# A change to a kernel

A Trainium2 kernel in raw Bass. Each change is traced through the code before it is run; then its result is given, and at the end why.

## The inputs

From the reference program:

~~~python
kernel_name = 'mk_xattn_ffn_d1_seqx_r4_77ce2e'
~~~

The reference program's inputs, by name, type and shape:

~~~text
x: float32 [16, 128, 512]
ctx_1024: float32 [16, 128, 256]
L0_xattn_Wq: float32 [512, 512]
L0_xattn_bq: float32 [512]
L0_xattn_Wk: float32 [256, 512]
L0_xattn_bk: float32 [512]
L0_xattn_Wv: float32 [256, 512]
L0_xattn_bv: float32 [512]
L0_xattn_Wkv_dca: float32 [256, 1024]
L0_xattn_bkv_dca: float32 [1024]
L0_xattn_qn_w: float32 [32]
L0_xattn_qn_b: float32 [32]
L0_xattn_kn_w: float32 [32]
L0_xattn_kn_b: float32 [32]
L0_xattn_kn_dca_w: float32 [32]
L0_xattn_kn_dca_b: float32 [32]
L0_xattn_Wo: float32 [512, 512]
L0_xattn_bo: float32 [512]
L0_ffn_kernel: float32 [512, 512]
L0_ffn_bias: float32 [512]
~~~

## The kernel

This version passes the check below. Parts that the changes do not touch are left out, as marked.

~~~python
from contextlib import ExitStack
import numpy as np
import concourse.bass as bass
from concourse import mybir
FP32 = mybir.dt.float32
FP32R = mybir.dt.float32r
FP16 = mybir.dt.float16
BF16 = mybir.dt.bfloat16
I32 = mybir.dt.int32
ALU = mybir.AluOpType
ACT = mybir.ActivationFunctionType
AX = mybir.AxisListType
class Batch:
    def __init__(self, const, reg=None):
        self.const, self.reg = const, reg
        self.parity = const % 2
    def back(self, n):
        return Batch(self.const - n, self.reg)
    def has(self, n):
        return self.reg is not None or self.const >= n
# ... lines 21 to 28 left out
class Signal:
    def __init__(self, sem, per_batch=1, step=1):
        self.sem, self.n, self.step = sem, per_batch, step
    def of(self, batch, k=None):
        k = self.n if k is None else k
        return self.sem, batch.scaled(self.n * self.step, k * self.step)
class ParitySignal:
    def __init__(self, sems, step=16):
        self.sems, self.step = sems, step
    def sem(self, batch):
        return self.sems[batch.parity]
    def of(self, batch):
        return self.sems[batch.parity], self.step * (batch.const // 2 + 1)
def xattn_ffn(nc, x, ctx, Wq, bq, Wk, bk, Wv, bv, Wkv_dca, bkv_dca, qn_w, qn_b, kn_w, kn_b,
              kn_dca_w, kn_dca_b, Wo, bo, ffn_kernel, ffn_bias, out, dca_scratch, stack_scratch):
    B, T, D = x.shape
# ... lines 45 to 47 left out
    H = 16
    HD = D // H
    P = 128
    XC, YC = D // P, CD // P
    G = 4
    HG = H // G
# ... lines 54 to 58 left out
    ROUND = 1.5 * 2.0 ** 23
    EXPONENT = 0x7F800000
    with ExitStack() as stack:
        def sb(name, shape, dt=FP32):
            return stack.enter_context(nc.sbuf_tensor(name, shape, dt))
        def signal(name, per_batch=1, step=1):
            return Signal(stack.enter_context(nc.semaphore(name)), per_batch, step)
        def parity_signal(name, step=16):
            return ParitySignal([stack.enter_context(nc.semaphore(f"{name}{p}")) for p in range(2)], step)
        bank = [stack.enter_context(nc.psum_tensor(f"bank{i}", [P, 512], FP32)) for i in range(8)]
        ident = sb("ident", [P, P])
# ... lines 70 to 78 left out
        wo_hi, wo_lo = sb("wo_hi", [P, XC, D], FP32R), sb("wo_lo", [P, XC, D], FP32R)
# ... lines 80 to 85 left out
        norm_rows = sb("norm_rows", [1, 6, HD, HG])
# ... lines 87 to 102 left out
        fk_scale = sb("fk_scale", [P, D])
# ... lines 104 to 118 left out
        q_t, k_t, f_z, f_y = (spent[0][:, i] for i in range(4))
        q_sq, k_sq, q_n, k_n = (spent[1][:, i] for i in range(4))
        f_cent, f_rnd, f_yr, f_u = (spent[2][:, i] for i in range(4))
# ... lines 122 to 125 left out
        ctx_out = ctx_flat.rearrange("p (h d) -> p h d", d=HD)
        x1 = spent[3]
        fk_abs = prob_store[:, 0]
        x_plus = y_dca[:].rearrange("p j n -> p (j n)")
# ... lines 130 to 135 left out
        q_hi, q_lo = sb("q_hi", [P, XC, P], FP16), sb("q_lo", [P, XC, P], FP16)
        k_hi, k_lo = sb("k_hi", [P, XC, P], FP16), sb("k_lo", [P, XC, P], FP16)
        q_stack = sb("q_stack", [P, 2, HG, XC, P], FP16)
        k_stack = sb("k_stack", [P, 2, HG, XC, P], FP16)
# ... lines 140 to 142 left out
        rden = sb("rden", [P, 2, HG, 2])
        seg_out = sb("seg_out", [P, 2, HG, 2, HD])
        cT_hi, cT_lo = sb("cT_hi", [P, XC, P], FP32R), sb("cT_lo", [P, XC, P], FP32R)
        f_stat, f_mv, f_small = sb("f_stat", [P, 6]), sb("f_mv", [P, 2]), sb("f_small", [P, 16])
        f_int = sb("f_int", [P, D], BF16)
# ... lines 148 to 177 left out
        kstack_in, qstack_in = parity_signal("kstack_in", 32), parity_signal("qstack_in", 64)
# ... lines 179 to 185 left out
        kraw_ready, qraw_ready, vaug_ready = signal("kraw_ready"), signal("qraw_ready"), signal("vaug_ready")
# ... lines 187 to 192 left out
        qn_ready, kn_ready = signal("qn_ready"), signal("kn_ready")
        qhi_ready, khi_ready = signal("qhi_ready"), signal("khi_ready")
        qlo_ready, klo_ready = signal("qlo_ready"), signal("klo_ready")
        dcacols_ready = signal("dcacols_ready", 2)
        qhi_put, qlo_put, k_put = signal("qhi_put", 1, 16), signal("qlo_put", 1, 16), signal("k_put", 2, 16)
# ... lines 198 to 204 left out
        ctx_ready = signal("ctx_ready", G)
        cT_ready, chi_ready, clo_ready = signal("cT_ready"), signal("chi_ready"), signal("clo_ready")
        attn_ready, x1_ready = signal("attn_ready"), signal("x1_ready")
        ln2_steps = signal("ln2_steps", 8)
        fcent_ready, frnd_ready, fint_ready = signal("fcent_ready"), signal("frnd_ready"), signal("fint_ready")
        fT_ready, fintT_ready, ffn_ready = signal("fT_ready"), signal("fintT_ready"), signal("ffn_ready")
        z_ready, zs_ready = signal("z_ready"), signal("zs_ready")
# ... lines 212 to 218 stand in the diff
            return wkv_raw[:, n].rearrange("p c (h s d) -> p c h s d", s=2, d=HD)[:, :, :, 0]
        def value_heads(n):
            return wkv_raw[:, n].rearrange("p c (h s d) -> p c h s d", s=2, d=HD)[:, :, :, 1]
        def stages(t, reg=None):
            found = []
            for ahead in (3, 2, 1, 0, -1, -2):
                c = t + ahead
                found.append(Batch(c, reg) if reg is not None or 0 <= c < B else None)
            return found
        def run(engine, step, setup=None):
            setup = setup or {}
            for t in range(-3, B + 2):
# ... lines 231 to 234 left out
        def _(sp):
# ... lines 236 to 261 left out
            def flat(t):
                return t.rearrange("p c n -> p (c n)")
            def store(E):
                sp.wait_ge(*result_ready.of(E))
                sp.dma_start(out[E.index()], result).then_inc(stored.sem, 16)
            def step(L, A, N, Bt, C, D):
# ... lines 268 to 273 left out
                if N is not None:
                    put = stack_scratch[N.parity]
                    pair = put.rearrange("w s (d g) n -> w (s d) (g n)", g=HG)
                    k_to, q_to = rows(k_stack[:, N.parity]), rows(q_stack[:, N.parity])
                    if N.has(2):
                        sp.wait_ge(*kstack_in.of(N.back(2)))
                        sp.wait_ge(*qstack_in.of(N.back(2)))
                    sp.wait_ge(*khi_ready.of(N))
                    sp.wait_ge(*dcacols_ready.of(N))
                    sp.dma_start(put[0, 0], flat(k_hi[:])).then_inc(k_put.sem, 16)
                    sp.wait_ge(*klo_ready.of(N))
                    sp.dma_start(put[0, 1], flat(k_lo[:])).then_inc(k_put.sem, 16)
                    sp.wait_ge(*qhi_ready.of(N))
                    sp.dma_start(put[1, 0], flat(q_hi[:])).then_inc(qhi_put.sem, 16)
                    sp.wait_ge(*qlo_ready.of(N))
                    sp.dma_start(put[1, 1], flat(q_lo[:])).then_inc(qlo_put.sem, 16)
# ... lines 290 to 292 left out
                    for copy in range(2):
                        sp.dma_start(k_to[2 * HD * copy:2 * HD * (copy + 1)], pair[0]).then_inc(kstack_in.sem(N), 16)
                    for part in range(2):
                        sp.wait_ge(*(qhi_put, qlo_put)[part].of(N))
                        for slot in (2 * part, 2 * part + 1):
                            sp.dma_start(q_to[HD * slot:HD * (slot + 1)], pair[1, HD * part:HD * (part + 1)]
                                         ).then_inc(qstack_in.sem(N), 16)
# ... lines 300 to 317 left out
            store(Batch(B - 1))
            sp.wait_ge(stored.sem, 16 * B)
        @block.gpsimd
        def _(pool):
            g = nc.gpsimd
            idents = (ident, ident16, identb)
# ... lines 324 to 339 left out
            g.memset(minus_round[:], -ROUND).then_inc(tiles_made.sem, 1)
# ... lines 341 to 345 left out
            def setup_rows():
# ... lines 347 to 357 left out
                g.tensor_copy(norm_rows[:], norm_w[0:1].unsqueeze(3).to_broadcast([1, 6, HD, HG])
                              ).then_inc(rows_made.sem, 1)
            def low_values():
                pool.wait_ge(wvhi_ready.sem, 2)
                for n in range(2):
                    g.tensor_tensor(value_half(wv_lo[:], n), value_heads(n), value_half(wv_hi[:].bitcast(FP32), n),
                                    ALU.subtract).then_inc(wvlo_ready.sem, 1)
            def step(L, A, N, Bt, C, D):
                def centred():
                    if C is not None:
                        if C.first():
                            pool.wait_ge(ffn_quantised.sem, 2)
                            pool.wait_ge(wolo_ready.sem, 1)
                            pool.wait_ge(outb_ready.sem, 1)
# ... lines 372 to 377 stand in the diff
                                        ).then_inc(fcent_ready.sem, 1)
                def low(lo, n, hi, n_ready, hi_ready, put, done, keys):
                    pool.wait_ge(*n_ready.of(N))
                    pool.wait_ge(*hi_ready.of(N))
                    if N.has(1):
                        pool.wait_ge(*put.of(N.back(1)))
                    g.tensor_tensor(lo[:, :, 0:keys], blocks(n)[:, :, 0:keys], hi[:, :, 0:keys], ALU.subtract
                                    ).then_inc(done.sem, 1)
# ... lines 386 to 391 left out
                def combine(gr):
                    pool.wait_ge(*seg_ready.of(Bt, gr + 1))
                    if Bt.has(1):
                        pool.wait_ge(*cT_ready.of(Bt.back(1)))
                    g.tensor_tensor(ctx_out[:, HG * gr:HG * (gr + 1)], seg_out[:, gr % 2, :, 0], seg_out[:, gr % 2, :, 1],
# ... lines 397 to 403 stand in the diff
                    g.tensor_tensor(f_z, f_z, fk_scale[:], ALU.mult).then_inc(zs_ready.sem, 1)
                if N is not None:
                    if N.first():
                        for j in range(2):
# ... lines 408 to 410 left out
                            g.tensor_tensor(kdca_lo[:, :, toks], blocks(dca_n[:, j]), kdca_hi[:, :, toks], ALU.subtract
                                            ).then_inc(dcalo_ready.sem, 1)
                        pool.wait_ge(dcalo_ready.sem, 2)
                        dca_columns()
                    else:
# ... lines 416 to 428 stand in the diff
                    g.tensor_scalar(f_rnd, f_cent, f_small[:, 8:9], ROUND, ALU.mult, ALU.add
                                    ).then_inc(frnd_ready.sem, 1)
                if Bt is not None:
                    if Bt.first():
                        pool.wait_ge(out_bias_ready.sem, 1)
                    pool.wait_ge(*xres_loaded.of(Bt))
                    if Bt.has(1):
                        pool.wait_ge(*x1_ready.of(Bt.back(1)))
                    g.tensor_tensor(x_plus, x_res[Bt.parity], out_bias[:], ALU.add).then_inc(xplus_ready.sem, 1)
# ... lines 438 to 441 left out
                if L is not None:
# ... lines 443 to 451 left out
                    g.tensor_scalar(x_norm[:, p], x_in[:, p], x_small[:, 0:1], x_small[:, 2:3], ALU.add, ALU.mult
# ... lines 453 to 458 left out
        def _(act):
            s = nc.scalar
            def copy(dst, src):
                return s.activation(dst, src, ACT.Copy)
# ... lines 463 to 480 left out
            def setup_keys():
                for n in range(2):
                    act.wait_ge(wkv_centred.sem, n + 1)
                    copy(value_half(wk_hi[:], n), key_heads(n)).then_inc(wkhi_ready.sem, 1)
            def setup_transposed():
                act.wait_ge(ydcaT_ready.sem, 1)
                copy(y_dcaT[:].rearrange("p j c n -> p (j c n)"), bank[7][:, :]).then_inc(ydcaT_copied.sem, 1)
            def setup_weights():
                for half in range(2):
                    act.wait_ge(wq_centred.sem, half + 1)
                    part = slice(XC // 2 * half, XC // 2 * (half + 1))
                    copy(wq_hi[:, part], wq_raw[:, part]).then_inc(wqhi_ready.sem, 1)
                for n in range(2):
                    act.wait_ge(wkv_in.sem, 16 * 2)
                    copy(value_half(wv_hi[:], n), value_heads(n)).then_inc(wvhi_ready.sem, 1)
            def setup_squares():
                for j in range(2):
                    act.wait_ge(kvdca_ready.sem, j + 1)
                    copy(kv_dca[:, j, 0], bank[4 + j][:, :]).then_inc(kvdca_copied.sem, 1)
                act.wait_ge(kvdca_copied.sem, 2)
                s.activation(dca_sq[:], kv_dca[:, :, 0], ACT.Square).then_inc(dcasq_ready.sem, 1)
            def setup_values():
                for j in range(2):
                    act.wait_ge(kvdca_ready.sem, j + 3)
                    copy(kv_dca[:, j, 1], bank[7 - j][:, :]).then_inc(kvdca_copied.sem, 1)
# ... lines 506 to 510 left out
            def setup_wo():
                act.wait_ge(wo_in.sem, 16)
                copy(wo_hi[:], wo_raw[:]).then_inc(wohi_ready.sem, 1)
# ... lines 514 to 522 left out
            def setup_ffn():
                act.wait_ge(fwide_ready.sem, 1)
                copy(fk_scale[:], bank[6][:, :]).then_inc(fkscale_ready.sem, 1)
                copy(fk_inv[:], bank[7][:, :]).then_inc(fkscale_ready.sem, 1)
            def step(L, A, N, Bt, C, D):
                def rsqrt(ln_at, exp_at, src, sig_in, ln_sig, exp_sig, batch, k):
                    act.wait_ge(*sig_in.of(batch, k))
                    s.activation(ln_at, src, ACT.Ln).then_inc(ln_sig.sem, 1)
                    act.wait_ge(*ln_sig.of(batch))
                    s.activation(exp_at, ln_at, ACT.Exp, scale=-0.5).then_inc(exp_sig.sem, 1)
                def flat(t):
                    return t.rearrange("p c n -> p (c n)")
                def expo(gr):
# ... lines 536 to 542 left out
                    s.activation(flat(probs[:, gr % 2]), bank[4 + gr % 2][:, :], ACT.Exp,
# ... lines 544 to 554 left out
                def high(hi, n, n_ready, keys, put, done):
# ... lines 556 to 558 left out
                    copy(hi[:, :, 0:keys], n.rearrange("p (c n) -> p c n", n=P)[:, :, 0:keys]).then_inc(done.sem, 1)
                if N is not None:
# ... lines 561 to 564 left out
                    copy(v_aug[0:MAIN, N.parity, :, 0:HD],
                         bank[3][0:MAIN, :].rearrange("p (h d) -> p h d", d=HD)).then_inc(vaug_ready.sem, 1)
                if A is not None:
# ... lines 568 to 570 left out
                    copy(flat(yT_hi[:]), bank[1][:, 0:CD]).then_inc(yhi_ready.sem, 1)
# ... lines 572 to 576 left out
                    copy(flat(xT_hi[:]), bank[0][:, :]).then_inc(xhi_ready.sem, 1)
                    if A.first():
                        setup_weights()
                if N is not None:
# ... lines 581 to 583 left out
                    normed(qT_ready, 2, P, 0, q_n, qn_ready, qlo_ready)
                    high(k_hi, k_n, kn_ready, MAIN, k_put, khi_ready)
                if Bt is not None:
# ... lines 587 to 589 left out
                    copy(maxT[:], bank[1][:, :].bitcast(BF16)[:, 0:P]).then_inc(maxT_ready.sem, 1)
                if N is not None:
                    high(q_hi, q_n, qn_ready, P, qhi_put, qhi_ready)
                    if N.first():
                        setup_wo()
                if A is not None:
# ... lines 596 to 598 left out
                    copy(k_raw[0:MAIN, A.parity], bank[3][0:MAIN, :]).then_inc(kraw_ready.sem, 1)
# ... lines 600 to 604 left out
                if A is not None:
# ... lines 606 to 608 left out
                    copy(q_raw[:, A.parity], bank[2][:, :]).then_inc(qraw_ready.sem, 1)
                if N is not None and N.first():
                    setup_values()
                if A is not None:
                    act.wait_ge(*kraw_ready.of(A))
                    if A.first():
                        act.wait_ge(wklo_ready.sem, 2)
                        act.wait_ge(wvlo_ready.sem, 2)
                    if A.has(1):
                        act.wait_ge(*kss_ready.of(A.back(1)))
# ... lines 619 to 625 stand in the diff
                    s.activation(f_int[:], f_rnd, ACT.Identity, bias=minus_round[:, 0:1]).then_inc(fint_ready.sem, 1)
                if Bt is not None:
                    expo(3)
                if C is not None:
                    act.wait_ge(*fT_ready.of(C))
                    if C.has(1):
                        act.wait_ge(*ffn_ready.of(C.back(1)))
                    copy(flat(f_intT[:]), bank[1][:, :].bitcast(BF16)[:, 0:P * XC]).then_inc(fintT_ready.sem, 1)
                if A is not None:
                    act.wait_ge(*qraw_ready.of(A))
                    if A.has(1):
                        act.wait_ge(*qss_ready.of(A.back(1)))
# ... lines 638 to 655 stand in the diff
                    copy(flat(cT_hi[:]), bank[6][:, :]).then_inc(chi_ready.sem, 1)
            run(act, step, {-2: setup_keys, -1: setup_heads})
        @block.vector
        def _(dve):
# ... lines 660 to 667 left out
            def by_head(ap):
                return ap.rearrange("p (c g d) -> p c g d", g=HG, d=HD)
            def head_inner(ap):
                return ap.rearrange("p (c d g) -> p c g d", g=HG, d=HD)
            def wide(ap):
                return ap.rearrange("p (c g) -> p c g", g=HG).unsqueeze(3).to_broadcast([ap.shape[0], XC, HG, HD])
            def centre(heads, means, done, parts=1):
                link(v.tensor_reduce(means, heads, AX.X, ALU.add))
                link(v.tensor_scalar(means, means, 1.0 / HD, None, ALU.mult))
                each = heads.shape[1] // parts
                for part in range(parts):
                    at = slice(each * part, each * (part + 1))
                    v.tensor_tensor(heads[:, at], heads[:, at],
                                    means[:, at].unsqueeze(3).to_broadcast([P, each, heads.shape[2], HD]),
                                    ALU.subtract).then_inc(done.sem, 1)
            def low_keys(n):
                dve.wait_ge(wkhi_ready.sem, n + 1)
                v.tensor_tensor(value_half(wk_lo[:], n), key_heads(n), value_half(wk_hi[:].bitcast(FP32), n),
                                ALU.subtract).then_inc(wklo_ready.sem, 1)
            def low_queries():
                for half in range(2):
                    dve.wait_ge(wqhi_ready.sem, half + 1)
                    part = slice(XC // 2 * half, XC // 2 * (half + 1))
                    v.tensor_tensor(wq_lo[:, part], wq_raw[:, part], wq_hi[:, part].bitcast(FP32), ALU.subtract
                                    ).then_inc(wqlo_ready.sem, 1)
            def low_output():
                dve.wait_ge(wohi_ready.sem, 1)
                v.tensor_tensor(wo_lo[:], wo_raw[:], wo_hi[:].bitcast(FP32), ALU.subtract).then_inc(wolo_ready.sem, 1)
            def setup_biases():
                dve.wait_ge(biases_in.sem, 64)
                link(v.tensor_reduce(bias_mean[:], bias_heads[:], AX.X, ALU.add))
                link(v.tensor_scalar(bias_mean[:], bias_mean[:], 1.0 / HD, None, ALU.mult))
                link(v.tensor_scalar(bias_heads[:], bias_heads[:], bias_mean[:, 0:1], None, ALU.subtract))
                for part in range(3):
                    cast = v.tensor_copy(bias_parts[:, part], bias_heads[:])
                    if part < 2:
                        link(cast)
                        link(v.tensor_tensor(bias_heads[:], bias_heads[:], bias_parts[:, part], ALU.subtract))
                    else:
                        cast.then_inc(bias_parted.sem, 1)
            def setup_norms():
                dve.wait_ge(norms_in.sem, 16 * 6)
                for n in range(3):
                    link(v.tensor_reduce(bound[:, 0:2], norm_w[:, 2 * n:2 * n + 2], AX.X, ALU.max,
                                         apply_absolute_value=True))
                    link(v.scalar_tensor_tensor(top[:, n:n + 1], bound[:, 0:1], float(HD) ** 0.5, bound[:, 1:2],
                                                ALU.mult, ALU.add))
# ... lines 715 to 718 left out
                link(v.tensor_tensor(exp_scale[:], pow2[:, 0:1].bitcast(FP32), pow2[:, 1:2].bitcast(FP32), ALU.mult))
                v.tensor_scalar(exp_scale[:], exp_scale[:], SCALE, None, ALU.mult).then_inc(pow2_ready.sem, 1)
# ... lines 721 to 734 left out
            def setup_squares():
                dve.wait_ge(dcasq_ready.sem, 1)
                link(v.tensor_reduce(dca_ss[:], dca_sq[:].rearrange("p j (h d) -> p j h d", d=HD), AX.X, ALU.add))
                v.tensor_scalar(dca_small[:, 0], dca_ss[:], 1.0 / HD, HEAD_EPS, ALU.mult, ALU.add
                                ).then_inc(dcass_ready.sem, 1)
            def setup_affine():
                dve.wait_ge(gcols_ready.sem, 1)
                v.tensor_scalar(affine[:, 0:2], bank[6][:, 0:2], pow2_inv[:, 0:1], None, ALU.mult
                                ).then_inc(affine_ready.sem, 1)
                v.tensor_scalar(affine[:, 2:6], bank[6][:, 2:6], pow2_inv[:, 1:2], None, ALU.mult
                                ).then_inc(affine_ready.sem, 1)
                link(v.tensor_copy(bv_cols[:], bank[6][:, 8:8 + 2 * XC]))
                v.tensor_tensor(bv_sum[:], bv_cols[:, 0:XC], bv_cols[:, XC:2 * XC], ALU.add
                                ).then_inc(bv_sum_ready.sem, 1)
            def setup_dca():
# ... lines 750 to 753 left out
                for j in range(2):
                    v.tensor_tensor(head_inner(dca_t[:, j]), by_head(kv_dca[:, j, 0]), wide(dca_small[:, 5, j]), ALU.mult
# ... lines 756 to 760 left out
            def setup_maxima():
                dve.wait_ge(fkT_ready.sem, 1)
                link(v.tensor_reduce(fk_cols[:, 0], bank[7][:, :].rearrange("p (c n) -> p c n", n=P), AX.X, ALU.max))
                link(v.tensor_scalar(fk_cols[:, 0], fk_cols[:, 0], TINY, 1.0 / QMAX, ALU.max, ALU.mult))
                v.reciprocal(fk_cols[:, 1], fk_cols[:, 0]).then_inc(fcols_ready.sem, 1)
            def setup_output():
                dve.wait_ge(outb_ready.sem, 1)
                dve.wait_ge(bo_in.sem, 16)
                v.tensor_tensor(out_bias[:], bank[7][:, :], bo_row[:], ALU.add).then_inc(out_bias_ready.sem, 1)
            def setup_ffn():
                dve.wait_ge(fb_in.sem, 16)
                link(v.tensor_reduce(fb_stat[:, 0:1], fb_row[:], AX.X, ALU.max, apply_absolute_value=True))
                link(v.tensor_scalar(fb_stat[:, 1:2], fb_stat[:, 0:1], TINY, 1.0 / QMAX, ALU.max, ALU.mult))
                link(v.reciprocal(fb_stat[:, 2:3], fb_stat[:, 1:2]))
                link(v.tensor_scalar(fb_row[:], fb_row[:], fb_stat[:, 2:3], ROUND, ALU.mult, ALU.add))
                v.tensor_scalar(fb_row[:], fb_row[:], ROUND, fb_stat[:, 1:2], ALU.subtract, ALU.mult
# ... lines 777 to 779 left out
                link(v.tensor_tensor(fk_raw[:], fk_raw[:], inverse, ALU.mult))
                v.tensor_scalar(fk_int[:], fk_raw[:], ROUND, ROUND, ALU.add, ALU.subtract
                                ).then_inc(ffn_quantised.sem, 1)
            def chain(batch, steps, k, ins):
                ins.then_inc(steps.sem, 1)
                dve.wait_ge(*steps.of(batch, k))
            def newton(k, a, guess, out_at):
                if k == 1:
                    return v.scalar_tensor_tensor(out_at, guess, -0.5, a, ALU.mult, ALU.mult)
                if k == 2:
                    return v.tensor_tensor(out_at, a, guess, ALU.mult)
                return v.scalar_tensor_tensor(out_at, a, 1.5, guess, ALU.add, ALU.mult)
            def row_scale(b):
                return f_small[:, 12 + 2 * b.parity:13 + 2 * b.parity]
            def finish(E):
                dve.wait_ge(*u_ready.of(E))
                if E.has(1):
                    dve.wait_ge(*stored.of(E.back(1)))
                v.scalar_tensor_tensor(result, f_u, row_scale(E), x1[:, E.const % 4], ALU.mult, ALU.add
                                       ).then_inc(result_ready.sem, 1)
            def step(L, A, N, Bt, C, D):
                def maxima(gr):
# ... lines 802 to 806 left out
                    for seg, lo, hi in ((0, 0, MAIN), (1, MAIN, P)):
                        v.tensor_reduce(neg_max[:, HG * gr:HG * (gr + 1), seg], s4[:, :, lo:hi], AX.X, ALU.max,
                                        negate=True).then_inc(max_ready.sem, 1)
                def normalise(gr):
                    dve.wait_ge(*pv_ready.of(Bt, gr + 1))
                    pv = bank[6 + gr % 2][:, 0:HG * VW].rearrange("p (h n) -> p h n", n=VW)
                    v.reciprocal(rden[:, gr % 2], pv[:, :, 2 * HD:VW]).then_inc(rden_ready.sem, 1)
                    dve.wait_ge(*rden_ready.of(Bt, gr + 1))
                    if gr >= 2:
                        dve.wait_ge(*ctx_ready.of(Bt, gr - 1))
                    elif Bt.has(1):
                        dve.wait_ge(*ctx_ready.of(Bt.back(1), gr + 3))
                    v.tensor_tensor(seg_out[:, gr % 2], pv[:, :, 0:2 * HD].rearrange("p h (s d) -> p h s d", d=HD),
                                    rden[:, gr % 2].unsqueeze(3).to_broadcast([P, HG, 2, HD]), ALU.mult
                                    ).then_inc(seg_ready.sem, 1)
                def flat(t):
                    return t.rearrange("p c n -> p (c n)")
                def low_part(lo, hi, src, hi_ready, lo_used, batch, done):
                    dve.wait_ge(*hi_ready.of(batch))
                    if batch.has(1):
                        dve.wait_ge(*lo_used.of(batch.back(1)))
                    v.tensor_tensor(flat(lo[:]), src, flat(hi[:]).bitcast(FP32), ALU.subtract).then_inc(done.sem, 1)
                def sum_squares(n, rows, sq, sq_ready, done):
# ... lines 830 to 834 left out
                    v.tensor_reduce(qk_ss[0:rows, n], grouped(sq[0:rows]), AX.X, ALU.add).then_inc(done.sem, 1)
                if N is not None:
                    dve.wait_ge(*qss_ready.of(N))
                    dve.wait_ge(*kss_ready.of(N))
                    if N.has(1):
                        dve.wait_ge(*qt_ready.of(N.back(1)))
# ... lines 841 to 848 stand in the diff
                    dve.wait_ge(*head_exp.of(N))
                    newton(1, qk_small[:, 0], qk_small[:, 2], qk_small[:, 3]).then_inc(head_steps.sem, 1)
                    dve.wait_ge(*head_steps.of(N, 2))
                    newton(2, qk_small[:, 3], qk_small[:, 2], qk_small[:, 4]).then_inc(head_steps.sem, 1)
# ... lines 853 to 857 left out
                    v.tensor_tensor(head_inner(k_t[0:MAIN]), by_head(k_raw[0:MAIN, N.parity]),
                                    wide(qk_small[0:MAIN, 5, 1]), ALU.mult).then_inc(kt_ready.sem, 1)
                    if N.has(1):
                        dve.wait_ge(*qT_ready.of(N.back(1)))
                    v.tensor_tensor(head_inner(q_t), by_head(q_raw[:, N.parity]), wide(qk_small[:, 5, 0]), ALU.mult
# ... lines 863 to 870 left out
                if Bt is not None:
# ... lines 872 to 874 left out
                    v.tensor_copy(max_parts[:, 0:2 * H], flat(neg_max[:])).then_inc(maxhi_ready.sem, 1)
                    dve.wait_ge(*maxhi_ready.of(Bt))
                    v.tensor_tensor(max_parts[:, 2 * H:4 * H], flat(neg_max[:]), max_parts[:, 0:2 * H], ALU.subtract
# ... lines 878 to 880 left out
                if C is not None:
                    if C.first():
                        dve.wait_ge(ffn_quantised.sem, 2)
                        dve.wait_ge(fkscale_ready.sem, 1)
                    dve.wait_ge(*attn_ready.of(C))
# ... lines 886 to 892 stand in the diff
                        dve.wait_ge(*z_ready.of(C.back(1)))
                    v.bn_stats(f_stat[:], x1[:, C.const % 4]).then_inc(ln2_steps.sem, 1)
                if C is not None:
                    dve.wait_ge(*ln2_steps.of(C, 1))
# ... lines 897 to 902 stand in the diff
                        dve.wait_ge(*yrnd_ready.of(D.back(1)))
                    v.tensor_tensor_reduce(f_y, f_z, fb_row[:], 1.0, TINY, ALU.add, ALU.max, f_small[:, 11:12]
                                           ).then_inc(yscale_steps.sem, 1)
                if D is not None:
                    dve.wait_ge(*yscale_steps.of(D, 1))
                    v.tensor_scalar(row_scale(D), f_small[:, 11:12], 1.0 / QMAX, None, ALU.mult
                                    ).then_inc(yscale_steps.sem, 1)
                if L is not None:
                    dve.wait_ge(*x_loaded.of(L))
                    if L.has(1):
                        dve.wait_ge(*xn_ready.of(L.back(1)))
                    v.bn_stats(x_stat[:], x_in[:, L.parity]).then_inc(ln1_steps.sem, 1)
# ... lines 915 to 930 stand in the diff
                                    ).then_inc(ln2_steps.sem, 1)
                    dve.wait_ge(*ln2_steps.of(C, 5))
                    v.tensor_scalar(f_small[:, 9:10], f_small[:, 7:8], TINY, 1.0 / QMAX, ALU.max, ALU.mult
# ... lines 934 to 939 stand in the diff
                    v.tensor_scalar(x_small[:, 0:1], x_mv[:, 0:1], -1.0, None, ALU.mult).then_inc(ln1_steps.sem, 1)
                    v.tensor_scalar(x_small[:, 1:2], x_mv[:, 1:2], LN_EPS, None, ALU.add).then_inc(ln1_steps.sem, 1)
                if C is not None:
                    dve.wait_ge(*ln2_rstd.of(C))
                    v.tensor_tensor(f_small[:, 10:11], f_small[:, 9:10], f_small[:, 6:7], ALU.mult
# ... lines 945 to 954 stand in the diff
                        setup_squares()
                    sum_squares(1, MAIN, k_sq, ksq_ready, kss_ready)
# ... lines 957 to 962 stand in the diff
                    sum_squares(0, P, q_sq, qsq_ready, qss_ready)
# ... lines 964 to 969 stand in the diff
        def _(pe):
            mm, tr = nc.tensor.matmul, nc.tensor.transpose
            def split_product(dst, xT_h, xT_l, w_h, w_l, chunks, bias, m):
                first = chunks[0] == 0
                end = xT_h.shape[1] - 1
                for c in chunks:
                    for a, w in ((xT_h, w_h), (xT_h, w_l), (xT_l, w_h)):
                        last = mm(dst, a[:, c, 0:m], w[:, c, :], start=first,
                                  stop=bias is None and c == end and a is xT_l)
                        first = False
                if bias is not None and chunks[-1] == end:
                    last = mm(dst, ones3[:, 0:m], bias, start=False, stop=True)
                return last
            pe.wait_ge(idents_made.sem, 3)
            def setup_transposed():
                pe.wait_ge(dca_in.sem, 16 * 2)
                for j in range(2):
                    for c in range(YC):
                        last = tr(bank[7][:, P * (YC * j + c):P * (YC * j + c + 1)], y_dca[:, j, P * c:P * (c + 1)],
                                  ident[:])
# ... lines 990 to 1004 left out
            def setup_columns():
                pe.wait_ge(rows_made.sem, 1)
                for n in range(6):
                    mm(bank[6][:, n:n + 1], norm_rows[0:1, n].rearrange("a d g -> a (d g)"), ident[0:1, 0:1],
                       start=True, stop=True)
                pe.wait_ge(bv_in.sem, 16 * 3)
                tr(bank[6][:, 8:16], bv_rows[:], ident[0:8, 0:8]).then_inc(gcols_ready.sem, 1)
            def setup_dca():
                for j in range(2):
                    pe.wait_ge(dcat_ready.sem, j + 1)
                    for c in range(XC):
                        last = tr(bank[4 + j][:, P * c:P * (c + 1)], dca_t[:, j, P * c:P * (c + 1)], ident[:])
                    last.then_inc(dcaT_ready.sem, 1)
            def setup_output():
                pe.wait_ge(fkabs_ready.sem, 1)
                pe.wait_ge(kvdca_copied.sem, 4)
                for c in range(XC):
                    last = tr(bank[7][:, P * c:P * (c + 1)], fk_abs[:, P * c:P * (c + 1)], ident[:])
# ... lines 1023 to 1025 left out
                for n in range(2):
                    for c in range(XC):
                        last = tr(bank[6 + n][:, P * c:P * (c + 1)],
                                  fk_cols[:, n, c:c + 1].to_broadcast([P, P]), ident[:])
# ... lines 1030 to 1036 left out
            def step(L, A, N, Bt, C, D):
                def scores(gr):
                    b = N if gr < 2 else Bt
                    if gr >= 2:
                        pe.wait_ge(*max_ready.of(b, 2 * (gr - 1)))
                    elif b.has(1):
                        pe.wait_ge(*probs_ready.of(b.back(1), gr + 3))
                    for h in range(HG):
                        last = mm(bank[4 + gr % 2][:, P * h:P * (h + 1)], q_stack[:, b.parity, h, gr],
                                  k_stack[:, b.parity, h, gr], start=True, stop=True)
                    last.then_inc(scores_ready.sem, 1)
                def shifted(gr):
                    if gr >= 2:
                        pe.wait_ge(*probs_ready.of(Bt, gr - 1))
                    for h in range(HG):
                        hh = HG * gr + h
# ... lines 1053 to 1056 left out
                def weigh(gr):
                    pe.wait_ge(*probs_ready.of(Bt, gr + 1))
                    if gr == 0:
                        pe.wait_ge(*vdca_loaded.of(Bt))
                        pe.wait_ge(*vaug_ready.of(Bt))
# ... lines 1062 to 1066 left out
                    if gr == 1 and Bt.has(1):
                        pe.wait_ge(*x1_ready.of(Bt.back(1)))
                    if gr >= 2:
                        pe.wait_ge(*seg_ready.of(Bt, gr - 1))
                    for h in range(HG):
                        last = mm(bank[6 + gr % 2][:, VW * h:VW * (h + 1)], probs[:, gr % 2, h],
                                  v_aug[:, Bt.parity, HG * gr + h], start=True, stop=True)
# ... lines 1074 to 1077 left out
                if A is not None:
                    p = A.parity
                    pe.wait_ge(*y_loaded.of(A))
                    for c in range(YC):
                        last = tr(bank[1][:, P * c:P * (c + 1)], y_in[:, p, P * c:P * (c + 1)], ident[:])
# ... lines 1083 to 1088 left out
                    for c in range(XC):
                        last = tr(bank[0][:, P * c:P * (c + 1)], x_norm[:, p, P * c:P * (c + 1)], ident[:])
                    last.then_inc(xT_ready.sem, 1)
                    if A.first():
                        setup_transposed()
                if Bt is not None:
                    scores(2)
                    scores(3)
# ... lines 1097 to 1106 stand in the diff
                        pe.wait_ge(affine_ready.sem, 2)
                        pe.wait_ge(bv_sum_ready.sem, 1)
                    pe.wait_ge(*kt_ready.of(N))
                    for c in range(XC):
                        last = tr(bank[6][:, P * c:P * c + MAIN], k_t[0:MAIN, P * c:P * (c + 1)], ident[0:MAIN, 0:MAIN])
# ... lines 1112 to 1114 left out
                    for c in range(XC):
                        last = tr(bank[2][:, P * c:P * (c + 1)], q_t[:, P * c:P * (c + 1)], ident[:])
                    last.then_inc(qT_ready.sem, 1)
                if Bt is not None:
# ... lines 1119 to 1123 left out
                    tr(bank[1][:, :].bitcast(BF16)[:, 0:P], max_parts[:], identb[:]).then_inc(maxP_ready.sem, 1)
                if A is not None:
# ... lines 1126 to 1131 left out
                    if N is not None:
                        pe.wait_ge(*vaug_ready.of(N))
                    split_product(bank[3][0:MAIN, :], yT_hi, yT_lo, wk_hi, wk_lo, range(YC), bias_split[:, 1], MAIN
# ... lines 1135 to 1137 left out
                if A is not None:
# ... lines 1139 to 1142 left out
                    if N is not None:
                        pe.wait_ge(*qn_ready.of(N))
                    split_product(bank[2][:, :], xT_hi, xT_lo, wq_hi, wq_lo, range(XC // 2), bias_split[:, 0], P)
# ... lines 1146 to 1150 left out
                if A is not None:
                    if A.first():
                        pe.wait_ge(wqlo_ready.sem, 2)
                    split_product(bank[2][:, :], xT_hi, xT_lo, wq_hi, wq_lo, range(XC // 2, XC), bias_split[:, 0], P
# ... lines 1155 to 1167 left out
                if C is not None:
                    pe.wait_ge(*fint_ready.of(C))
                    if A is not None:
                        pe.wait_ge(*ylo_ready.of(A))
                    for c in range(XC):
                        last = tr(bank[1][:, :].bitcast(BF16)[:, P * c:P * (c + 1)], f_int[:, P * c:P * (c + 1)], identb[:])
# ... lines 1174 to 1179 stand in the diff
                    pe.wait_ge(*fintT_ready.of(C))
# ... lines 1181 to 1192 stand in the diff
                        last = tr(bank[6][:, P * c:P * (c + 1)],
                                  ctx_out[:, HG * c:HG * (c + 1)].rearrange("p h d -> p (h d)"), ident[:])
                    last.then_inc(cT_ready.sem, 1)
                if A is not None:
# ... lines 1197 to 1199 left out
                    split_product(bank[3][0:MAIN, :], yT_hi, yT_lo, wv_hi, wv_lo, range(YC), None, MAIN
# ... lines 1201 to 1221 left out
~~~

## The check

Each version is built for the chip and then run in the instruction-level simulator with its race detector on. The run must end, and the outputs must be finite and agree with the reference within bounds. A version can fail by a data race, a semaphore race, a deadlock, NaN or inf, wrong values, a read of memory that it has not written, or a refusal by the build. The simulator fills memory that was never written with NaN and refuses most reads of bytes that still belong to an earlier tile.

## Change 1, to the kernel above

~~~diff
--- before.py
+++ after.py
@@ -212,7 +212,13 @@
         yscale_steps = signal("yscale_steps", 3)
         yrnd_ready, u_ready, result_ready = signal("yrnd_ready"), signal("u_ready"), signal("result_ready")
         stored = signal("stored", 1, 16)
+        tailT_ready, tailhi_ready, taillo_ready = signal("tailT_ready"), signal("tailhi_ready"), signal("taillo_ready")
         block = stack.enter_context(nc.Block())
+        def final(batch):
+            return batch.const == B - 1
+        tail_bank = (bank[2], bank[5])
+        def half_chunks(t, half):
+            return t[:, XC // 2 * half:XC // 2 * (half + 1)]
         def value_half(t, n):
             return t.rearrange("p c (n h d) -> p n c h d", n=2, d=HD)[:, n]
         def key_heads(n):
@@ -372,6 +378,8 @@
                         pool.wait_ge(*ln2_steps.of(C, 4))
                         g.tensor_tensor(f_small[:, 6:7], f_small[:, 1:2], minus_half[:], ALU.pow
                                         ).then_inc(ln2_rstd.sem, 1)
+                        if final(C):
+                            return
                         if C.has(1):
                             pool.wait_ge(*frnd_ready.of(C.back(1)))
                         g.tensor_scalar(f_cent, x1[:, C.const % 4], f_small[:, 0:1], 1.0, ALU.add, ALU.mult
@@ -397,7 +405,7 @@
                                     ALU.add).then_inc(ctx_ready.sem, 1)
                 if A is not None and A.first():
                     low_values()
-                if D is not None:
+                if D is not None and not final(D):
                     pool.wait_ge(*z_ready.of(D))
                     if D.first():
                         pool.wait_ge(fkscale_ready.sem, 1)
@@ -416,13 +424,13 @@
                         dca_columns()
                     low(k_lo, k_n, k_hi, kn_ready, khi_ready, k_put, klo_ready, MAIN)
                 centred()
-                if D is not None:
+                if D is not None and not final(D):
                     pool.wait_ge(*yscale_steps.of(D))
                     if D.has(1):
                         pool.wait_ge(*u_ready.of(D.back(1)))
                     g.tensor_scalar(f_yr, f_y, f_small[:, 13:14], ROUND, ALU.mult, ALU.add
                                     ).then_inc(yrnd_ready.sem, 1)
-                if C is not None:
+                if C is not None and not final(C):
                     pool.wait_ge(*ln2_steps.of(C, 7))
                     if C.has(1):
                         pool.wait_ge(*fint_ready.of(C.back(1)))
@@ -619,7 +627,7 @@
                     s.activation(k_sq[0:MAIN], k_raw[0:MAIN, A.parity], ACT.Square).then_inc(ksq_ready.sem, 1)
                 if Bt is not None:
                     expo(2)
-                if C is not None:
+                if C is not None and not final(C):
                     act.wait_ge(*frnd_ready.of(C))
                     if C.has(1):
                         act.wait_ge(*fT_ready.of(C.back(1)))
@@ -638,18 +646,24 @@
                     s.activation(q_sq, q_raw[:, A.parity], ACT.Square).then_inc(qsq_ready.sem, 1)
                 if N is not None and N.first():
                     setup_ffn()
-                if D is not None:
+                if D is not None and not final(D):
                     act.wait_ge(*yrnd_ready.of(D))
                     if D.has(1):
                         act.wait_ge(*result_ready.of(D.back(1)))
                     s.activation(f_u, f_yr, ACT.Relu, bias=minus_round[:, 0:1]).then_inc(u_ready.sem, 1)
-                if C is not None:
+                if Bt is not None and final(Bt):
+                    act.wait_ge(*attn_ready.of(Bt.back(1)))
+                    for half in range(2):
+                        act.wait_ge(tailT_ready.sem, half + 1)
+                        copy(half_chunks(cT_hi, half), half_chunks(tail_bank[half][:, :].rearrange("p (c n) -> p c n", n=P), half)
+                             ).then_inc(tailhi_ready.sem, 1)
+                if C is not None and not final(C):
                     act.wait_ge(*ffn_ready.of(C))
                     act.wait_ge(*ln2_steps.of(C))
                     if C.has(1):
                         act.wait_ge(*yscale_steps.of(C.back(1), 1))
                     s.activation(f_z, bank[0][:, :], ACT.Copy, scale=f_small[:, 10:11]).then_inc(z_ready.sem, 1)
-                if Bt is not None:
+                if Bt is not None and not final(Bt):
                     act.wait_ge(*cT_ready.of(Bt))
                     if Bt.has(1):
                         act.wait_ge(*attn_ready.of(Bt.back(1)))
@@ -841,8 +855,23 @@
                         dve.wait_ge(*kt_ready.of(N.back(1)))
                     chain(N, head_steps, 1, v.tensor_scalar(qk_small[:, 0], qk_ss[:], 1.0 / HD, HEAD_EPS,
                                                             ALU.mult, ALU.add))
-                if C is not None:
+                def low_query():
+                    dve.wait_ge(*qn_ready.of(N))
+                    dve.wait_ge(*qhi_ready.of(N))
+                    if N.has(1):
+                        dve.wait_ge(*qlo_put.of(N.back(1)))
+                    v.tensor_tensor(flat(q_lo[:]), q_n, flat(q_hi[:]), ALU.subtract).then_inc(qlo_ready.sem, 1)
+                if D is not None and final(D):
+                    finish(D.back(1))
+                if C is not None and not final(C):
                     low_part(cT_lo, cT_hi, bank[6][:, :], chi_ready, attn_ready, C, clo_ready)
+                if C is not None and final(C):
+                    for half in range(2):
+                        dve.wait_ge(tailhi_ready.sem, half + 1)
+                        v.tensor_tensor(half_chunks(cT_lo, half),
+                                        half_chunks(tail_bank[half][:, :].rearrange("p (c n) -> p c n", n=P), half),
+                                        half_chunks(cT_hi, half).bitcast(FP32), ALU.subtract
+                                        ).then_inc(taillo_ready.sem, 1)
                 if N is not None:
                     if N.first():
                         setup_dca()
@@ -886,7 +915,8 @@
                     dve.wait_ge(*xplus_ready.of(C))
                     if C.has(4):
                         dve.wait_ge(*result_ready.of(C.back(4)))
-                    v.tensor_tensor(x1[:, C.const % 4], bank[7][:, :], x_plus, ALU.add).then_inc(x1_ready.sem, 1)
+                    v.tensor_tensor(x1[:, C.const % 4], bank[3 if final(C) else 7][:, :], x_plus, ALU.add
+                                    ).then_inc(x1_ready.sem, 1)
                 if C is not None:
                     dve.wait_ge(*x1_ready.of(C))
                     if C.has(1):
@@ -897,6 +927,13 @@
                     chain(C, ln2_steps, 2, v.bn_aggr(f_mv[:], f_stat[:]))
                     v.tensor_scalar(f_small[:, 0:1], f_mv[:, 0:1], -1.0, None, ALU.mult).then_inc(ln2_steps.sem, 1)
                     v.tensor_scalar(f_small[:, 1:2], f_mv[:, 1:2], LN_EPS, None, ALU.add).then_inc(ln2_steps.sem, 1)
+                    if final(C):
+                        dve.wait_ge(*ln2_steps.of(C, 4))
+                        dve.wait_ge(*frnd_ready.of(C.back(1)))
+                        v.tensor_scalar(f_cent, x1[:, C.const % 4], f_small[:, 0:1], None, ALU.add
+                                        ).then_inc(fcent_ready.sem, 1)
+                if N is not None and A is None:
+                    low_query()
                 if D is not None:
                     dve.wait_ge(*zs_ready.of(D))
                     if D.has(1):
@@ -915,16 +952,14 @@
                 if D is not None:
                     dve.wait_ge(*yscale_steps.of(D, 2))
                     v.reciprocal(f_small[:, 13:14], row_scale(D)).then_inc(yscale_steps.sem, 1)
-                if N is not None:
-                    dve.wait_ge(*qn_ready.of(N))
-                    dve.wait_ge(*qhi_ready.of(N))
-                    if N.has(1):
-                        dve.wait_ge(*qlo_put.of(N.back(1)))
-                    v.tensor_tensor(flat(q_lo[:]), q_n, flat(q_hi[:]), ALU.subtract).then_inc(qlo_ready.sem, 1)
+                if N is not None and A is not None:
+                    low_query()
                     if N.first():
                         setup_columns()
                         setup_maxima()
                         low_output()
+                if Bt is not None and final(Bt):
+                    normalise(0)
                 if C is not None:
                     dve.wait_ge(*fcent_ready.of(C))
                     v.tensor_reduce(f_small[:, 7:8], f_cent, AX.X, ALU.max, apply_absolute_value=True
@@ -934,6 +969,13 @@
                                     ).then_inc(ln2_steps.sem, 1)
                     dve.wait_ge(*ln2_steps.of(C, 6))
                     v.reciprocal(f_small[:, 8:9], f_small[:, 9:10]).then_inc(ln2_steps.sem, 1)
+                    if final(C):
+                        dve.wait_ge(*ln2_steps.of(C, 7))
+                        dve.wait_ge(*fint_ready.of(C.back(1)))
+                        v.tensor_scalar(f_rnd, f_cent, f_small[:, 8:9], ROUND, ALU.mult, ALU.add).then_inc(frnd_ready.sem, 1)
+                        dve.wait_ge(*frnd_ready.of(C))
+                        dve.wait_ge(*fT_ready.of(C.back(1)))
+                        v.tensor_scalar(f_int[:], f_rnd, ROUND, None, ALU.subtract).then_inc(fint_ready.sem, 1)
                 if L is not None:
                     dve.wait_ge(*ln1_steps.of(L, 1))
                     chain(L, ln1_steps, 2, v.bn_aggr(x_mv[:], x_stat[:]))
@@ -945,10 +987,11 @@
                                     ).then_inc(ln2_steps.sem, 1)
                 if Bt is not None and Bt.first():
                     setup_output()
-                if D is not None and D.has(1):
+                if D is not None and D.has(1) and not final(D) and (Bt is None or not final(Bt)):
                     finish(D.back(1))
-                if Bt is not None:
+                if Bt is not None and not final(Bt):
                     normalise(0)
+                if Bt is not None:
                     normalise(1)
                 if A is not None:
                     if A.first():
@@ -957,6 +1000,8 @@
                 if Bt is not None:
                     normalise(2)
                     normalise(3)
+                    if final(Bt):
+                        finish(D.back(1))
                     if Bt.first():
                         setup_ffn()
                 if A is not None:
@@ -964,6 +1009,19 @@
                 if N is not None:
                     maxima(0)
                     maxima(1)
+                if C is not None and final(C):
+                    dve.wait_ge(*ffn_ready.of(C))
+                    dve.wait_ge(*ln2_steps.of(C))
+                    dve.wait_ge(*yscale_steps.of(C.back(1), 1))
+                    v.scalar_tensor_tensor(f_z, bank[0][:, :], f_small[:, 10:11], fk_scale[:], ALU.mult, ALU.mult
+                                           ).then_inc(zs_ready.sem, 1)
+                if D is not None and final(D):
+                    dve.wait_ge(*yscale_steps.of(D))
+                    dve.wait_ge(*u_ready.of(D.back(1)))
+                    v.tensor_scalar(f_yr, f_y, f_small[:, 13:14], ROUND, ALU.mult, ALU.add).then_inc(yrnd_ready.sem, 1)
+                    dve.wait_ge(*yrnd_ready.of(D))
+                    dve.wait_ge(*result_ready.of(D.back(1)))
+                    v.tensor_scalar(f_u, f_yr, ROUND, 0.0, ALU.subtract, ALU.max).then_inc(u_ready.sem, 1)
             run(dve, step, {-2: setup_keys, -1: setup_affine})
             finish(Batch(B - 1))
         @block.tensor
@@ -1097,10 +1155,19 @@
                 if C is not None:
                     if C.first():
                         pe.wait_ge(wolo_ready.sem, 1)
-                    pe.wait_ge(*chi_ready.of(C))
-                    pe.wait_ge(*clo_ready.of(C))
-                    split_product(bank[7][:, :], cT_hi, cT_lo, wo_hi, wo_lo, range(XC), None, P
-                                  ).then_inc(attn_ready.sem, 1)
+                    if final(C):
+                        pe.wait_ge(*vaug_ready.of(C))
+                        for half in range(2):
+                            pe.wait_ge(tailhi_ready.sem, half + 1)
+                            pe.wait_ge(taillo_ready.sem, half + 1)
+                            done = split_product(bank[3][:, :], cT_hi, cT_lo, wo_hi, wo_lo,
+                                                 range(XC // 2 * half, XC // 2 * (half + 1)), None, P)
+                        done.then_inc(attn_ready.sem, 1)
+                    else:
+                        pe.wait_ge(*chi_ready.of(C))
+                        pe.wait_ge(*clo_ready.of(C))
+                        split_product(bank[7][:, :], cT_hi, cT_lo, wo_hi, wo_lo, range(XC), None, P
+                                      ).then_inc(attn_ready.sem, 1)
                 if N is not None:
                     if N.first():
                         setup_dca()
@@ -1174,6 +1241,22 @@
                     last.then_inc(fT_ready.sem, 1)
                 if Bt is not None:
                     weigh(3)
+                def early_scores():
+                    pe.wait_ge(*kstack_in.of(N))
+                    pe.wait_ge(*qstack_in.of(N))
+                    scores(0)
+                    scores(1)
+                def tail_context(half):
+                    pe.wait_ge(*ctx_ready.of(Bt, 2 * half + 2))
+                    for c in range(XC // 2 * half, XC // 2 * (half + 1)):
+                        done = tr(tail_bank[half][:, P * c:P * (c + 1)],
+                                  ctx_out[:, HG * c:HG * (c + 1)].rearrange("p h d -> p (h d)"), ident[:])
+                    done.then_inc(tailT_ready.sem, 1)
+                if N is not None and A is None:
+                    early_scores()
+                if Bt is not None and final(Bt):
+                    pe.wait_ge(*qn_ready.of(Bt))
+                    tail_context(0)
                 if C is not None:
                     if C.first():
                         pe.wait_ge(ffn_quantised.sem, 2)
@@ -1181,12 +1264,11 @@
                     for c in range(XC):
                         last = mm(bank[0][:, :], f_intT[:, c, :], fk_int[:, c, :], start=c == 0, stop=c == XC - 1)
                     last.then_inc(ffn_ready.sem, 1)
-                if N is not None:
-                    pe.wait_ge(*kstack_in.of(N))
-                    pe.wait_ge(*qstack_in.of(N))
-                    scores(0)
-                    scores(1)
-                if Bt is not None:
+                if N is not None and A is not None:
+                    early_scores()
+                if Bt is not None and final(Bt):
+                    tail_context(1)
+                if Bt is not None and not final(Bt):
                     pe.wait_ge(*ctx_ready.of(Bt))
                     pe.wait_ge(*seg_ready.of(Bt))
                     for c in range(XC):
~~~

### Trace

1. Hunks in order.
- Semaphores: adds `tailT_ready`, `tailhi_ready`, `taillo_ready`, plus `final`, `tail_bank` (banks 2 and 5) and `half_chunks`.
- Pool: for the final batch, `centred` returns after `ln2_rstd`; the `f_z`, `f_yr` and `f_rnd` work is skipped.
- Act: the final `f_int`, `f_u`, `f_z` and bank 6 copy are dropped; two half copies of `cT_hi` from banks 2 and 5 are added.
- DVE: `low_query` becomes a function, called earlier when A is None; the final `cT_lo` is made in halves; final `x1` reads bank 3; final `f_cent`, `f_rnd`, `f_int`, `f_z`, `f_yr`, `f_u` move here; `normalise(0)` and `finish` move at the tail.
- PE: the final output product goes to bank 3 in two halves; `early_scores` precedes the FFN product when A is None; `tail_context` replaces the bank 6 transposes.

2. Trips that change. `stages` gives L=t+3, A=t+2, N=t+1, Bt=t, C=t-1, D=t-2. At t=B-2, N is final and A is None. At t=B-1, Bt is final, C=B-2, D=B-3. At t=B, C is final and D=B-2. At t=B+1, D is final. A middle trip (for example t=2 with large B) keeps its old order, since every `final` is false and A exists.

3. Is each batch finished once? The middle call is skipped when Bt or D is final. At t=B-1, `finish(D.back(1))` gives B-4 after `normalise(3)`; at t=B the ordinary place gives B-3; at t=B+1 the head of the step gives B-2; `finish(Batch(B - 1))` ends it. The t=B-1 call lacks `D.has(1)`, so it needs B of at least 4. B is 16, by `B, T, D = x.shape` and the input list; the four `x1` slots and `C.has(4)` fit it.

4. Can t=B-2 deadlock? DVE reaches `low_query` after the N block has written `q_t`. It waits for `qn_ready` and `qhi_ready`; Act produces these after PE's q transpose, and `qhi_ready` also after the `maxT` copy, whose source `max_parts` DVE wrote earlier. Nothing printed there needs a later DVE instruction. PE's `early_scores` waits for `qstack_in`, hence `qlo_ready`, and for `probs_ready` 3 and 4 of B-2, produced by `expo(2)` and `expo(3)`. Act runs both before anything needing `ffn_ready` of C. No cycle is seen.

5. Can early `normalise(0)` at t=B-1 block? It waits for `pv_ready` 1, from `weigh(0)`, which needs `expo(0)`. PE prints only `weigh(3)` after the `fint_ready` wait, so `weigh(0)` lies earlier; its exact line is left out. `expo(0)` precedes `expo(2)` through `shifted`'s `probs_ready` wait, and `expo(2)` precedes Act's `frnd_ready` wait. So `pv_ready` does not need the C steps that DVE has put behind `normalise(0)`.

6. Does the delayed `finish(B-4)` hold Act? Act's `f_u` for B-3 waits `result_ready` of B-4. DVE gets there after `normalise(3)`, needing `weigh(3)` and `expo(3)`; `expo(3)` is before `f_u` on Act, and Pool's combines wait only on `seg_ready` and older `cT_ready`. Pool's `f_yr` for B-3 waits `u_ready` of B-4 from the preceding trip. Act then advances.

7. PE at t=B-1: `tail_context(0)` wants `ctx_ready` 4(B-1)+2, which needs `normalise(1)`. DVE before that waits on `fcent_ready` and `ln2_rstd`, both Pool, neither on FFN of B-2. FFN then runs, then `tail_context(1)`. Act waits `tailT_ready` 1 and 2 before `f_z` of B-2; PE needs nothing from that `f_z` first. Chunk c holds heads 4c to 4c+3, so half 0 needs groups 0 and 1, as the count says.

8. Is bank 2 free? Its last reader is the q normalisation of the final batch; `pe.wait_ge(*qn_ready.of(Bt))` orders it. Bank 5 was last read by `expo(3)`; `weigh(3)` waited `probs_ready` 4 before `tail_context(1)`. DVE's maxima of bank 5 precede that exponential through `max_parts` and `maxT`. Act reads a tail bank after `tailT_ready`, and DVE after `tailhi_ready` for the same half, so Act on bank 5 and DVE on bank 2 may overlap but are in different banks. The Trainium skill's PSUM page forbids only the same bank and quadrant.

9. Bank 3: `vaug_ready` of the final batch follows Act's last bank 3 read, so the product may write. `split_product` starts with chunk 0 and `first` true; the second call has `chunks[0]` = 2, so it begins with start False and accumulates; stop falls at c=3 with `xT_l`. No other group opens in bank 3 between. `x1` reads bank 3 after `attn_ready`. `cT_hi` and `cT_lo` rewrites follow `attn_ready` of B-2 (Act waits it; DVE inherits through `tailhi_ready`).

10. Semaphores with two incrementers. `frnd_ready`: DVE's increment follows a wait on `fint_ready` of B-2, hence Act's own wait. `fint_ready`: DVE first waits `fT_ready` of B-2, after PE's wait. `fcent_ready`: DVE waits `frnd_ready` of B-2, later on Pool. `zs_ready`: DVE already waited Pool's B-2 value this trip. `yrnd_ready` and `u_ready`: `dve.wait_ge(*u_ready.of(D.back(1)))` follows Act's use of B-2. Each wait is therefore met by one increment only.

11. Same-engine hazards, since the Vector engine page says DRAIN does not make read-after-write safe. `x1` to `f_cent`: `x1_ready` waited, `ln2_steps` 4 waited. `f_cent` to the reduction: `fcent_ready`. `f_rnd`: step 7 and `frnd_ready`. `f_z` to the reduction: `zs_ready` at t=B+1. `f_yr` to `f_u` to `finish`: `yrnd_ready`, `u_ready`. Columns: `f_small` 8 is rewritten after Pool's read (`frnd_ready` was waited at `f_cent`), 10 after Act's (`z_ready`), 13 after Pool's (`yrnd_ready` of B-2).

12. Trip t=B on DVE: `z_ready` B-2 comes from Act's t=B-1; Pool's `ln2_rstd` follows `ln2_steps` 4; `f_z` waits `ffn_ready`, which needs `fint_ready` (DVE, earlier) and Act's `f_intT` copy, placed before `f_u`. At t=B+1 `finish(B-2)` needs Act's `f_u`, whose `result_ready` B-3 came at t=B. Row scales alternate columns 12 and 14; B-3's is read before the final one is written.

13. Dropped increments: `z_ready`, `chi_ready`, `clo_ready`, `cT_ready` of the final batch. Their printed waits name non-final batches or `back(1)`; none remains unmet.

14. Arithmetic and operands: `(x1 + f_small0)` equals the old times 1.0; subtracting ROUND matches the bias; max with 0.0 matches Relu; `f_z` keeps the multiplication order. The new `f_z` instruction has one PSUM input. The bitcast slice matches `wq_hi[:, part].bitcast(FP32)`.

15. Weighing: no fault in the printed lines. The riskiest new access is the bank 5 transpose of the tail, closed by `pe.wait_ge(*probs_ready.of(Bt, gr + 1))` in `weigh(3)`; remaining doubt is hidden lines. A pass is expected.

Verdict before the run: it passes the check (chance of passing: 85 in 100).

### Result

The version passed the check. It also gave the right result on a Trainium2 chip.

## Why change 1 passed

A near version failed with a data race:

~~~text
PsumBankConflict: PSUM bank conflict (core 0): Activation READ(bank2) and the earlier PE WRITE(bank2) both use PSUM bank 2, partitions 0-31, and nothing orders them: the earlier instruction is PE instruction #2089 and engine Activation is only synchronized with PE instructions through #2083.
Prior Instruction I-7119 :  PE Matmult out=[dt.float32@bank2_set+384:[[512, 128], [1, 128]]] in=[dt.float32@ident_set:[[128, 128], [1, 128]], dt.float32@finals_set+896:[[1024, 128], [1, 128]]] start_tensor_calc=True stop_tensor_calc=True is_transpose=True tile_size=(128, 128) tile_position=(0, 0)  update:S[tailT_ready]++1
[cut]
~~~

From that version to this one:

~~~diff
--- before.py
+++ after.py
@@ -217,4 +217,5 @@
         def final(batch):
             return batch.const == B - 1
+        tail_bank = (bank[2], bank[5])
         def half_chunks(t, half):
             return t[:, XC // 2 * half:XC // 2 * (half + 1)]
@@ -655,5 +656,5 @@
                     for half in range(2):
                         act.wait_ge(tailT_ready.sem, half + 1)
-                        copy(half_chunks(cT_hi, half), half_chunks(bank[2][:, :].rearrange("p (c n) -> p c n", n=P), half)
+                        copy(half_chunks(cT_hi, half), half_chunks(tail_bank[half][:, :].rearrange("p (c n) -> p c n", n=P), half)
                              ).then_inc(tailhi_ready.sem, 1)
                 if C is not None and not final(C):
@@ -869,5 +870,5 @@
                         dve.wait_ge(tailhi_ready.sem, half + 1)
                         v.tensor_tensor(half_chunks(cT_lo, half),
-                                        half_chunks(bank[2][:, :].rearrange("p (c n) -> p c n", n=P), half),
+                                        half_chunks(tail_bank[half][:, :].rearrange("p (c n) -> p c n", n=P), half),
                                         half_chunks(cT_hi, half).bitcast(FP32), ALU.subtract
                                         ).then_inc(taillo_ready.sem, 1)
@@ -1249,5 +1250,5 @@
                     pe.wait_ge(*ctx_ready.of(Bt, 2 * half + 2))
                     for c in range(XC // 2 * half, XC // 2 * (half + 1)):
-                        done = tr(bank[2][:, P * c:P * (c + 1)],
+                        done = tr(tail_bank[half][:, P * c:P * (c + 1)],
                                   ctx_out[:, HG * c:HG * (c + 1)].rearrange("p h d -> p (h d)"), ident[:])
                     done.then_inc(tailT_ready.sem, 1)
~~~

The riskiest place is the split transpose of the last batch. After `tail_context(0)`, Act waits only for `tailT_ready` 1 and copies half 0, while PE goes on to the FFN product and then `tail_context(1)`. Nothing makes PE wait for that copy: no `tailhi_ready` wait stands before `tail_context(1)`. The line that keeps it right is `tail_bank = (bank[2], bank[5])`: PE writes half 1 into bank 5 while Act reads half 0 in bank 2.

The near version put both halves in `bank[2]`. The message names an Activation read and a PE write at `bank2_set+384`, chunk 3, the transpose that increments `tailT_ready`. Activation is synchronised through #2083 and the write is #2089. Four FFN matmuls and two transposes make those six instructions, which fits #2083 as the last transpose of half 0 (likely; the message does not name it).

The columns are disjoint, but the PSUM page's rule is by bank and 32-partition quadrant, whatever the columns, and the message applies it. The same split parts Act's half 1 read from DVE's half 0 read (not run as a failure). Bank 5 itself is free because `weigh(3)` waited for `probs_ready` 4; bank 2 because PE waits for `qn_ready`.

The trace in hindsight. Forecast right. Step 8 decided it: it freed banks 2 and 5 and saw the halves in different banks. It tested only Act against DVE, though, and never put PE's half 1 write beside Act's half 0 read, the pair the near version's run names. Step 15 ranked bank 5's old reader as the riskiest access, which was a lesser risk. Step 5 placed `weigh(0)` on left-out lines; the pass settles it for this build. Recounts hold: `ctx_ready` 4(B-1)+2 for half 0, second chunk range starting at 2, stop at c=3.

To carry over. When a PSUM result is split into halves so that a reader starts on one while PE writes the next, check that the halves lie in different banks or different 32-partition quadrants, or that PE waits for the reader; disjoint columns of one bank and quadrant are not enough.
